# A change to a kernel

A Trainium2 kernel in raw Bass. Each change is traced through the code before it is run; then its result is given, and at the end why.

## The inputs

From the reference program:

~~~python
kernel_name = 'mk_conv_preact_d2_conv_nhwc256_r4_9e721c'
~~~

The reference program's inputs, by name, type and shape:

~~~text
x: float32 [8, 32, 32, 64]
L0_conv_wg: float32 [3, 3, 64]
L0_conv_wg1: float32 [3, 3, 64]
L0_conv_g_gamma: float32 [64]
L0_conv_g_beta: float32 [64]
L0_conv_g_mean: float32 [64]
L0_conv_g_var: float32 [64]
L0_conv_g1_gamma: float32 [64]
L0_conv_g1_beta: float32 [64]
L0_conv_g1_mean: float32 [64]
L0_conv_g1_var: float32 [64]
L0_conv_out_gamma: float32 [64]
L0_conv_out_beta: float32 [64]
L0_conv_out_mean: float32 [64]
L0_conv_out_var: float32 [64]
L1_conv_w_offset: float32 [3, 3, 64, 27]
L1_conv_b_offset: float32 [27]
L1_conv_filt: float32 [64, 64, 3, 3]
~~~

## The kernel

This version passes the check below. Parts that the changes do not touch are left out, as marked.

~~~python
import concourse.bass as bass
from concourse import mybir
from contextlib import ExitStack
import numpy as np
B, H, W, C = 8, 32, 32, 64
P = 128
UNITS = B
SIDES = P // H
WS = W // SIDES
WC = WS * C
GROUP_SIZE = 2
GROUPS = C // GROUP_SIZE
K2 = 9
OFFS = 3 * K2
DT, BN_EPS, GN_EPS = 0.2, 0.001, 1e-05
STEPS = 5
NDIR = 5
# ... lines 18 to 23 left out
PAIRS = WS // 2
# ... lines 25 to 32 left out
RING = 4
# ... lines 34 to 39 left out
C_MASK = len(NAMES) * P
C_BASE = C_MASK + C
C_ALL = C_BASE + WS * 2 * K2
CONST_PARTS = ((0, PLACE["diff"]), (PLACE["diff"], PLACE["smooth"]), (PLACE["smooth"], PLACE["minus"]),
               (PLACE["minus"], C_MASK), (C_MASK, C_ALL))
EYE, DIFF, SMOOTH, SHIFTS, PLACES = range(len(CONST_PARTS))
# ... lines 46 to 55 left out
OWN, TO_RIGHT, TO_BELOW, TO_LEFT, TO_ABOVE = range(NDIR)
TURNED_COEF = {"O": OWN, "R": TO_LEFT, "U": TO_BELOW, "L": TO_RIGHT, "B": TO_ABOVE, "C": NDIR, "F": NDIR + 1}
AT_Y = 3 * C + 2 * WC + H
AT_RIGHT, AT_BELOW = (C, AT_Y), (AT_Y, C)
AT_LEFT, AT_ABOVE = (2 * C + WC, AT_Y + WC), (AT_Y + WC, 2 * C + WC)
AT_OWN = AT_Y + 2 * WC + H
# ... lines 62 to 103 stand in the diff
copy1@15 tC+3 copy0@16 copy1@16 copy0@17 relu+3 copy1@17 copy0@18 copy1@18 squares2+3 squares1+4 root2+3
copy0@19 haloc+3 copy1@19 main2+3 root1+4 main1+4 sig+3 cb0+4 gxs+4 copy0@20 gys+4 copy1@20 log+4 gate0+4 cb1+4
exp+4 copy0@21 dcopy+4 c0+4 copy1@21 gate1+4 pcopy+4 copy0@22 edgec+4 copy1@22 tR+4 copy0@23 tL+4 tU+4 tB+4 tO+4
tF+4 copy1@23 tC+4 copy0@24 copy1@24 copy0@25 relu+4 copy1@25 copy0@26 copy1@26 squares2+4 squares1+5 root2+4
copy0@27 haloc+4 copy1@27 main2+4 root1+5 main1+5 sig+4 cb0+5 gxs+5 copy0@28 gys+5 copy1@28 log+5 gate0+5 cb1+5
exp+5 copy0@29 dcopy+5 c0+5 copy1@29 gate1+5 pcopy+5 copy0@30 edgec+5 copy1@30 tR+5 copy0@31 tL+5 tU+5 tB+5 tO+5
tF+5 copy1@31 tC+5 copy0@32 copy1@32 copy0@33 relu+5 copy1@33 copy0@34 copy1@34 squares2+5 squares1+6 root2+5
copy0@35 haloc+5 copy1@35 main2+5 root1+6 main1+6 sig+5 cb0+6 gxs+6 copy0@36 gys+6 copy1@36 log+6 gate0+6 cb1+6
exp+6 copy0@37 dcopy+6 c0+6 copy1@37 gate1+6 pcopy+6 copy0@38 edgec+6 copy1@38 tR+6 copy0@39 tL+6 tU+6 tB+6 tO+6
tF+6 copy1@39 tC+6 copy0@40 copy1@40 copy0@41 relu+6 copy1@41 copy0@42 copy1@42 squares2+6 squares1+7 root2+6
copy0@43 haloc+6 copy1@43 main2+6 root1+7 main1+7 sig+6 cb0+7 gxs+7 copy0@44 gys+7 copy1@44 log+7 gate0+7 cb1+7
exp+7 copy0@45 dcopy+7 c0+7 copy1@45 gate1+7 pcopy+7 copy0@46 edgec+7 copy1@46 tR+7 copy0@47 tL+7 tU+7 tB+7 tO+7
tF+7 copy1@47 tC+7 copy0@48 copy1@48 copy0@49 relu+7 copy1@49 copy0@50 copy1@50 squares2+7 root2+7 copy0@51
haloc+7 copy1@51 main2+7 sig+7 copy0@52 copy1@52 copy0@53 copy1@53 copy0@54 copy1@54 copy0@55 copy1@55 copy0@56
# ... lines 118 to 127 stand in the diff
conv0b+2 conv0+2 filt@4 flip0@5 conv1a+2 conv1b+2 flip1@5 conv1+2 filt@5 flip0@6 edge+2 own+2 flip1@6 fR+2
filt@6 flip0@7 stx0+2 sty0+2 fL+2 fU+2 sto0+2 fB+2 stx1+2 fO+2 sty1+2 fF+2 flip1@7 sto1+2 fC+2 filt@7 flip0@8
stx2+2 sty2+2 sto2+2 flip1@8 stx3+2 sty3+2 filt@8 sto3+2 sum1+3 flip0@9 stx4+2 sty4+2 sto4+2 flip1@9 back+2
filt@9 flip0@10 sum2+2 flip1@10 filt@10 sq2+2 flip0@11 sq1+3 halo+2 flip1@11 turn2+2 filt@11 off+2 turn+3 gx+3
init+3 row+2 flip0@12 gy+3 conv0a+3 flip1@12 conv0b+3 conv0+3 filt@12 flip0@13 conv1a+3 conv1b+3 flip1@13
conv1+3 filt@13 flip0@14 edge+3 own+3 flip1@14 fR+3 filt@14 flip0@15 stx0+3 sty0+3 fL+3 fU+3 sto0+3 fB+3 stx1+3
fO+3 sty1+3 fF+3 flip1@15 sto1+3 fC+3 filt@15 flip0@16 stx2+3 sty2+3 sto2+3 flip1@16 stx3+3 sty3+3 filt@16
sto3+3 sum1+4 flip0@17 stx4+3 sty4+3 sto4+3 flip1@17 back+3 filt@17 flip0@18 sum2+3 flip1@18 filt@18 sq2+3
# ... lines 136 to 161 left out
FILLS = {"sum1": [("sum1", 0, "dve", "mean1")],
# ... lines 163 to 166 left out
         "conv0": [("conv0", 5, "act", "gate0")],
         "conv1": [("conv1", 5, "act", "gate1")],
         "own": [("own", 1, "dve", "coef0")],
         "edge": [("edge", 5, "act", "edgec")],
         "fR": [("tR", 5, "act", "tR")],
         "fL": [("tL", 5, "act", "tL")],
         "fF": [("tF", 5, "act", "tF")],
         "fC": [("tC", 5, "act", "tC")],
         "fU": [("tU", 0, "act", "tU")],
         "fB": [("tB", 0, "act", "tB")],
         "fO": [("tO", 1, "act", "tO")],
         "sum2": [("sum2", 3, "dve", "mean2")],
         "sq2": [("sq2", 2, "dve", "var2")],
         "halo": [("halo", 3, "act", "haloc")],
         "turn2": [("main2", 2, "act", "main2"), ("edges2", 3, "dve", "edges2")],
         "off": [("off", 3, "act", "sig")],
         "row": [("row", 2, "dve", "rowc")]}
FIRST_FILLS = {"turn": [("main1", 5, "act", "main1"), ("edges1", 6, "dve", "edges1")],
# ... lines 185 to 191 stand in the diff
PLAN = [(u,) + fill for name, u in PE_ORDER
        for fill in (u == 0 and FIRST_FILLS.get(name) or FILLS.get(name, []))]
AT = {fill[:2]: n for n, fill in enumerate(PLAN)}
EMPTIED = {}
for engine, order in (("act", ACT_ORDER), ("dve", DVE_ORDER)):
    when = {piece: n for n, piece in enumerate(order)}
    mine = sorted((when[f[4], f[0]], n) for n, f in enumerate(PLAN) if f[3] == engine)
    for count, (_, n) in enumerate(mine):
        EMPTIED[PLAN[n][:2]] = (engine, count + 1)
def build_program(nc, x_in, taps_in, offw_in, filt_in, offb_in, const_in, out_dram):
    f32, u32 = mybir.dt.float32, mybir.dt.uint32
    ALU, ACT, AX = mybir.AluOpType, mybir.ActivationFunctionType, mybir.AxisListType
    table = nc.dram_tensor("table", [ENTRIES, ENTRY], f32, kind="Internal").ap()
    table_y = table.rearrange("(b y x) e -> b y x e", b=B, y=TY)
    with ExitStack() as ctx:
        def sb(name, shape, dt=f32):
            return ctx.enter_context(nc.sbuf_tensor(name, shape, dt))
        def sem(name):
            return ctx.enter_context(nc.semaphore(name))
# ... lines 211 to 213 left out
        same_c = const[:, C_MASK:C_MASK + C]
# ... lines 215 to 217 left out
        ones = sb("ones", [P, P])
# ... lines 219 to 227 left out
        x1 = [x_ring[u % RING] for u in range(UNITS)]
        xc2 = sb("xc2", [P, WC])
        squares2 = sb("squares2", [P, WC])
        xn = sb("xn", [P, WC])
# ... lines 232 to 238 left out
        xc, squares = (p_arr, xc2), (r_arr, squares2)
        y_T = squares2[:, :]
        d_arr = sb("d_arr", [P, WC])
        c0 = sb("c0", [P, WC])
        force = sb("force", [P, WC])
        edge = sb("edge", [P, 2 * C])
        sum_x, dif_x = c0[:, 0:WC - 2 * C], force[:, 0:WC - 2 * C]
        coef = sb("coef", [P, NDIR, WC])
# ... lines 247 to 253 stand in the diff
        scalars = sb("scalars", [P, 4])
        one, b_const, log_const, minus_one = (scalars[:, i:i + 1] for i in range(4))
        unused = sb("unused", [P, UNUSED])
        pos = sb("pos", [P, WS * 2 * K2])
        low = sb("low", [P, WS * 2 * K2])
# ... lines 259 to 265 left out
        own_0, own_x = pixels[:, 0, 0:2, :], pixels[:, 1, 0:2, :]
# ... lines 267 to 270 left out
        banks = ctx.enter_context(nc.psum_tensor("banks", [P, 8, WC], f32))
# ... lines 272 to 278 left out
        s_const = [sem(f"const_in{i}") for i in range(len(CONST_PARTS))]
        s_taps, s_offw, s_filt, s_offb = (
            sem(n) for n in ("taps_in", "offw_in", "filt_in", "offb_in"))
        s_x = [sem(f"x_in{u}") for u in range(UNITS)]
        s_ones = sem("ones_set")
# ... lines 284 to 293 left out
        s_preset_bank = sem("bank_written_once")
# ... lines 295 to 298 left out
        s_full = sem("bank_full")
        s_act = sem("bank_emptied_by_act")
        s_dve = sem("bank_emptied_by_dve")
        s_rows = [[sem(f"row_{what}{i}_ready") for i in (1, 2)] for what in ("sums", "squares")]
        s_square = [sem(f"squares{i}_ready") for i in (1, 2)]
        s_sd = [sem(f"sd{i}_ready") for i in (1, 2)]
        s_xn = sem("xn_ready")
# ... lines 306 to 313 left out
        s_edge_rows = sem("moved_edge_rows_ready")
        s_d = sem("d_copied")
        s_c0 = sem("c0_ready")
        s_edge = sem("edge_ready")
        s_coef = sem("coefficients_ready")
# ... lines 319 to 325 stand in the diff
        s_prod = sem("products_ready")
        s_h = sem("h_ready")
        s_y = sem("y_scaled")
        s_back = sem("y_turned_back")
        s_layer = sem("layer_added")
# ... lines 331 to 351 left out
        def bank(u, what):
            return banks[:, PLAN[AT[u, what]][2], :]
        def full(u, what):
            return AT[u, what] + 1
        def emptied(u, what):
            engine, count = EMPTIED[u, what]
            return {"act": s_act, "dve": s_dve}[engine], count
        def turned_free(engine, u, what):
            if u:
                engine.wait_ge(s_full, full(u - 1, {"1": "conv1", "2": "off"}[what[-1]]))
# ... lines 362 to 369 left out
        def source(m):
            return banks[:, (3, 2)[m % 2], :]
# ... lines 372 to 375 left out
        EDGE = slice(H, 2 * P - H)
        EDGE_T = slice(LEFT * P + H, (RIGHT + 1) * P - H)
# ... lines 378 to 383 left out
        def load_side(engine, u, i):
            engine.dma_start(x1[u][i * H:(i + 1) * H, :],
                             x_in[u * H:(u + 1) * H, i * WC:(i + 1) * WC]).then_inc(s_x[u], 16)
        def store_sides(engine, u, first, cols, sides):
            for s in sides:
                at = s * WC + first * C
                engine.dma_start(out_dram[u * H:(u + 1) * H, at:at + cols * C],
                                 x1[u][s * H:(s + 1) * H, first * C:(first + cols) * C]).then_inc(s_store, 16)
# ... lines 392 to 401 left out
        def _(sp):
            def load_const(i):
                a, b = CONST_PARTS[i]
                sp.dma_start(const[:, a:b], const_in[:, a:b]).then_inc(s_const[i], 16)
# ... lines 406 to 428 left out
            def write_table(u):
                sp.wait_ge(*emptied(u, "halo"))
# ... lines 431 to 434 left out
            def fetch_far(u, first, last):
                if first == 0:
                    sp.wait_ge(s_table, 16 * TABLE_DMAS * (u + 1))
                    sp.wait_ge(*emptied(u, "row"))
# ... lines 439 to 450 left out
            for u in range(UNITS):
# ... lines 452 to 454 left out
                for g in range(GROUPS_U):
# ... lines 456 to 460 left out
                    if g == 0 and RING <= u + RING - 1 < UNITS:
                        sp.wait_ge(s_store, 16 * SIDES * (u * GROUPS_U + 1))
# ... lines 463 to 466 left out
            sp.wait_ge(s_store, 16 * SIDES * (UNITS * GROUPS_U + 1))
# ... lines 468 to 475 left out
        own_0 = own_0.rearrange("p a (w c) -> p (a w) c", c=C)
        own_x = own_x.rearrange("p a (w c) -> p (a w) c", c=C)
        @block.gpsimd
        def _(pool):
            def first_own_sums():
                gx, gy = wc(gates[:, 0, :]), wc(gates[:, 1, :])
                pool.wait_ge(*emptied(0, "conv0"))
                pool.tensor_tensor(own_x[:, 1:WS - 1, :], gx[:, 2:WS, :], gx[:, 0:WS - 2, :], ALU.subtract).then_inc(s_pool_own, 1)
                pool.wait_ge(*emptied(0, "conv1"))
                pool.tensor_tensor(own_0[:, :, 1:C - 1], gy[:, :, 2:C], gy[:, :, 0:C - 2], ALU.subtract).then_inc(s_pool_own, 1)
                pool.tensor_tensor(own_0[:, :, 0:1], gy[:, :, 1:2], gy[:, :, C - 1:C], ALU.subtract).then_inc(s_pool_own, 1)
# ... lines 487 to 492 stand in the diff
            ins.then_inc(s_scalars, 1)
            pool.memset(xT[:, :, :, :].rearrange("p i d n -> p (i d n)"), 0.0)
            pool.memset(xn2[:, 0, :], 0.0)
            for at in (0, C + WC, 2 * C + 2 * WC):
# ... lines 497 to 513 left out
                        ).then_inc(arrived(col, k), 16)
        @block.vector
        def _(dve):
            steps = [0]
            def seq(ins):
# ... lines 519 to 535 stand in the diff
                    dve.wait_ge((s_xn, s_xn2)[i], u)
                dve.wait_ge(s_full, full(u, f"sum{which}"))
                dve.tensor_tensor(grouped(xc[i][:, :]), grouped(x1[u][:, :]),
                                  per_group(bank(u, f"sum{which}")[:, 0:GROUPS], WS), ALU.subtract).then_inc(s_dve, 1)
            def variance(u, which):
                dve.wait_ge(s_full, full(u, f"sq{which}"))
                dve.tensor_scalar(gve[which - 1][:, :], bank(u, f"sq{which}")[:, 0:GROUPS], GN_EPS, None, ALU.add)\
                   .then_inc(s_dve, 1)
            def scale(u, which, dst):
                i = which - 1
# ... lines 546 to 552 left out
            def set_constants():
                dve.memset(ones[:, :], 1.0 / (H * W * GROUP_SIZE)).then_inc(s_ones, 1)
# ... lines 555 to 574 left out
            def gate_shifts():
                dve.wait_ge(s_const[PLACES], 16)
# ... lines 577 to 579 left out
            def conv_weights():
                dve.wait_ge(s_const[PLACES], 16)
# ... lines 582 to 586 left out
            def differences():
                dve.wait_ge(s_xn, 1)
                dve.tensor_tensor(sum_x, xn[:, 2 * C:], xn[:, 0:WC - 2 * C], ALU.add).then_inc(s_dif, 1)
                dve.tensor_tensor(dif_x, xn[:, 2 * C:], xn[:, 0:WC - 2 * C], ALU.subtract).then_inc(s_dif, 1)
            def turned_edges(u, what):
                dve.wait_ge(s_full, full(u, what))
# ... lines 593 to 595 left out
                for dh in ROW_ORDER:
                    ins = dve.tensor_copy(*shifted_rows(rows(xT[:, int(what[-1]) - 1, dh, EDGE_T]), rows(bank(u, what)[:, EDGE]), dh))
                    ins.then_inc(s_dve if dh == ROW_ORDER[-1] else s_edge_rows, 1)
# ... lines 599 to 608 left out
            def force_term(u):
                dve.wait_ge(s_d, u + 1)
                if u:
                    dve.wait_ge(s_h, u * STEPS)
                else:
                    dve.wait_ge(s_full, full(u, "gx"))
                dve.tensor_tensor(force[:, :], dp, xn[:, :], ALU.mult).then_inc(s_force, 1)
            def gate_term(u, i):
                dve.wait_ge(*emptied(u, f"conv{i}"))
                dve.wait_ge(s_d, u + 1)
# ... lines 619 to 639 left out
                dve.tensor_tensor(below[:, :, C - 1:C], q[:, :, 0:1], dy[:, :, 0:1], ALU.subtract)
                dve.tensor_tensor(up[:, :, 1:C], q[:, :, 0:C - 1], dy[:, :, 0:C - 1], ALU.add)
                dve.tensor_tensor(up[:, :, 0:1], q[:, :, C - 1:C], dy[:, :, C - 1:C], ALU.add).then_inc(s_coef, 1)
            def own_coefficient(u):
                dve.wait_ge(s_full, full(u, "own"))
# ... lines 645 to 658 stand in the diff
                dve.wait_ge(s_full, full(u, "own"))
                dve.wait_ge(s_d, u + 1)
                if u:
                    dve.wait_ge(s_h, STEPS * u)
                else:
                    first_rims()
                dve.scalar_tensor_tensor(own_prod, own_of(u), 6.0, d_arr[:, :], ALU.add, ALU.mult).then_inc(s_first, 1)
# ... lines 666 to 677 left out
            def seed(u, m):
                n = u * STEPS + m
                dve.wait_ge(s_c0, u + 1)
                if m % 2 == 0:
                    dve.wait_ge(*emptied(u, "tC"))
                dve.wait_ge(s_prod, 5 * n)
                if u == 0:
                    dve.tensor_tensor(target(m), (c0[:, :], c0_T)[1 - m % 2], target(m), ALU.mult).then_inc(s_seeded, 1)
                    return
                if m % 2 == 0:
                    dve.wait_ge(*emptied(u, "tF"))
                seq(dve.tensor_tensor(target(m), (c0[:, :], c0_T)[1 - m % 2], target(m), ALU.mult))
                dve.tensor_tensor(target(m), (force[:, :], force_T)[1 - m % 2], target(m), ALU.add).then_inc(s_seeded, 1)
            def products_x(u, m):
# ... lines 692 to 694 left out
                else:
                    dve.wait_ge(s_init, u + 1)
                    dve.wait_ge(s_edge, u + 1)
                    dve.wait_ge(*emptied(u, "edge"))
                    if u == 0:
                        dve.wait_ge(s_setup, 1)
                if m % 2:
                    for what in "RL":
                        dve.wait_ge(*emptied(u, "t" + what))
# ... lines 704 to 706 left out
                ins = dve.tensor_tensor(prod[:, right:right + WC], k[:, TO_RIGHT * WC:(TO_RIGHT + 1) * WC], h, ALU.mult)
                if odd:
                    first, far = P - H, WC - 2 * P + H
                    ins = dve.tensor_tensor(both(right - H, left + WC - right + H, [1, H]),
                                            two_of(k, TO_RIGHT * WC + first, gap + far, [1, H]), two_of(h, first, far, [1, H]),
                                            ALU.mult)
                ins.then_inc(s_prod, 1)
            def products_y(u, m):
# ... lines 715 to 718 left out
                if odd:
                    for what in "UB":
                        dve.wait_ge(*emptied(u, "t" + what))
# ... lines 722 to 730 left out
            def own_product(u, m):
                h = source(m)
                if m == 0:
                    dve.wait_ge(s_init, u + 1)
# ... lines 735 to 737 left out
                if m % 2:
                    dve.wait_ge(*emptied(u, "tO"))
                dve.tensor_tensor(own_prod, coefficients(m)[:, 0:WC], h, ALU.mult).then_inc(s_prod, 1)
            def final_add(u):
                dve.wait_ge(s_back, u + 1)
                dve.tensor_tensor(x1[u][:, :], banks[:, 3, :], x1[u][:, :], ALU.add).then_inc(s_layer, 1)
# ... lines 744 to 748 left out
            def positions(u, what, first, last):
# ... lines 750 to 754 left out
                else:
                    done = u + 2 if u else 1
                    if u == 0:
                        dve.wait_ge(s_const[PLACES], 16)
                    else:
                        dve.wait_ge(s_corners, u)
                dve.wait_ge(s_full, full(u, what))
# ... lines 762 to 772 left out
            def far_addresses(u):
                dve.wait_ge(s_full, full(u, "row"))
# ... lines 775 to 777 left out
                dve.tensor_scalar(far_at[0:n, u % 2, :], bank(u, "row")[0:n, 0:P], float(u * TY * TX + LO * TX + LO),
                                  4.0 * ENTRY, ALU.add, ALU.mult).then_inc(s_dve, 1)
            def corner_weights(u):
                dy, dx = wo(ps)[:, :, 0:K2], wo(ps)[:, :, K2:2 * K2]
                corner = corner_w[:, u % 2, :, :].rearrange("p w (k j) -> p w k j", j=4)
                dve.wait_ge(*emptied(u, "off"))
# ... lines 784 to 818 left out
            def weigh(col, weights, a, b, entries):
                return dve.tensor_tensor(weighted[:, col % 2, :, a:b, :].rearrange("p q k c -> p k q c"),
                                         entries.rearrange("p k (q c) -> p k q c", c=C),
                                         weights[:, a:b, :].unsqueeze(3).to_broadcast([P, b - a, 4, C]), ALU.mult)
            set_constants()
# ... lines 824 to 833 stand in the diff
                    bn_shifts()
                elif name == "bnpc":
                    gate_taps()
                elif name == "shw":
                    gate_shifts()
# ... lines 839 to 850 left out
                elif name == "scale1":
                    if n:
                        dve.wait_ge(s_init, n)
                        dve.wait_ge(s_force, n)
                    scale(n, 1, grouped(xn[:, :])).then_inc(s_xn, 1)
# ... lines 856 to 906 left out
        def _(act):
            steps = [0]
            def seq(ins):
                steps[0] += 1
                ins.then_inc(s_a, 1)
                act.wait_ge(s_a, steps[0])
# ... lines 913 to 927 left out
            def turned_main(u, what):
                act.wait_ge(s_full, full(u, what))
# ... lines 930 to 932 left out
                for dh in ROW_ORDER:
                    ins = act.activation(*shifted_rows(rows(xT[:, int(what[-1]) - 1, dh, 0:PAIRS * P]), rows(bank(u, what)), dh),
                                         ACT.Copy)
                    ins.then_inc(s_act if dh == ROW_ORDER[-1] else s_main_rows, 1)
            def gate_half(u, i):
                act.wait_ge(s_full, full(u, f"conv{i}"))
                act.activation(gates[:, i, :], bank(u, f"conv{i}"), ACT.Relu).then_inc(s_act, 1)
            def preset_gate(u, g):
                act.wait_ge(s_bias, 1)
                if u == 0 and g == 1:
                    act.wait_ge(s_preset_bank, 1)
                else:
                    act.wait_ge(*emptied(u, ("main1", "conv0")[g]))
                act.activation(wc(bank(u, f"conv{g}")), every_col(bias[:, g, :], WS), ACT.Copy).then_inc(s_preset[g], 1)
            def turned_coefficient(u, what):
                act.wait_ge(s_full, full(u, "t" + what))
# ... lines 949 to 954 left out
                act.activation(coef_T[:, TURNED_COEF[what], :], bank(u, "t" + what), ACT.Copy).then_inc(s_act, 1)
            def normed_output(u):
                act.wait_ge(s_h, (u + 1) * STEPS)
                act.wait_ge(s_bn_out, 1)
                act.activation(y_T, target(0), ACT.Relu, bias=bn_shift[:, 2:3], scale=bn_scale[:, 2:3]).then_inc(s_y, 1)
            def copy_part(col, r):
# ... lines 961 to 964 left out
                act.activation(sampled_T[:, col % 2, a * P:b * P], turned[:, 0:(b - a) * P], ACT.Copy).then_inc(s_sT, 1)
# ... lines 966 to 971 left out
            for name, n in ACT_ORDER:
# ... lines 973 to 979 left out
                elif name == "gxs":
                    act.wait_ge(s_full, full(n, "gx"))
                    seq(act.activation(b_sq, b_sq, ACT.Square, scale=0.5))
                    act.activation(t_arr, b_sq, ACT.Identity, bias=b_const, scale=2.5).then_inc(s_b, 1)
                elif name == "gys":
                    act.wait_ge(s_full, full(n, "gy"))
# ... lines 986 to 995 left out
                elif name == "dcopy":
                    act.wait_ge(s_dp, n + 1)
                    act.activation(d_arr[:, :], dp, ACT.Copy).then_inc(s_d, 1)
                elif name == "c0":
                    act.wait_ge(s_d, n + 1)
                    if n:
                        act.wait_ge(s_seeded, n * (STEPS - 1))
                    else:
                        act.wait_ge(s_full, full(n, "gy"))
                    act.activation(c0[:, :], d_arr[:, :], ACT.Identity, bias=minus_one, scale=5.0).then_inc(s_c0, 1)
                elif name == "pcopy":
                    act.wait_ge(*emptied(n, "conv1" if n else "conv0"))
                    act.wait_ge(s_p, n + 1)
                    act.activation(p_ps, p_arr[:, :], ACT.Copy).then_inc(s_p_ps, 1)
                elif name == "edgec":
                    act.wait_ge(s_full, full(n, "edge"))
                    act.activation(coef[:, TO_RIGHT, WC - C:WC], bank(n, "edge")[:, 0:C], ACT.Copy)
                    act.activation(coef[:, TO_LEFT, 0:C], bank(n, "edge")[:, C:2 * C], ACT.Copy).then_inc(s_act, 1)
                elif name == "biasc":
                    act.wait_ge(s_full, full(0, "bias"))
                    act.activation(bias[:, :, :].rearrange("p g c -> p (g c)"), bank(0, "bias")[:, 0:2 * C], ACT.Copy)\
# ... lines 1017 to 1022 stand in the diff
                    turned_coefficient(n, name[1])
                elif name == "relu":
                    normed_output(n)
                elif name == "haloc":
                    act.wait_ge(s_full, full(n, "halo"))
                    act.activation(xn2[:, WS + 1, :], bank(n, "halo")[:, 0:C], ACT.Copy).then_inc(s_act, 1)
                elif name == "sig":
# ... lines 1030 to 1035 left out
                elif name == "sides":
                    act.wait_ge(*emptied(n, "halo"))
# ... lines 1038 to 1046 left out
        def _(pe):
            def wait_bank_empty(u, what):
                n = AT[u, what]
                before = [f for f in PLAN[:n] if f[2] == PLAN[n][2]]
                if before and before[-1][3]:
                    pe.wait_ge(*emptied(*before[-1][:2]))
            def mm(dst, lhsT, rhs, start=False, stop=False):
# ... lines 1054 to 1062 stand in the diff
                    ins = flip(bank(u, main)[:, i * P:(i + 1) * P], src[:, i * P:(i + 1) * P], eye, i == 0)
                ins.then_inc(s_full, 1)
                wait_bank_empty(u, edges)
                flip(bank(u, edges)[:, 0:P], src[:, (PAIRS - 1) * P:PAIRS * P], M["prev"])
                flip(bank(u, edges)[:, P:2 * P], src[:, 0:P], M["next"]).then_inc(s_full, 1)
            x, last = xn[:, :], WC - C
            inner = slice(C, WC - C)
            def first_gradient_x(u):
                wait_bank_empty(u, "gx")
# ... lines 1072 to 1079 left out
                mm(dst[:, last:], M["smooth_at_right"], x[:, last - C:last], stop=True).then_inc(s_full, 1)
            def first_gradient_y(u):
                wait_bank_empty(u, "gy")
# ... lines 1083 to 1091 left out
                mm(dst[:, inner], M["diff"], sum_x, stop=True).then_inc(s_full, 1)
            def gradient_x(u):
                wait_bank_empty(u, "gx")
# ... lines 1095 to 1100 left out
                mm(dst[:, last:], M["smooth_at_right"], x[:, last - C:last], stop=True).then_inc(s_full, 1)
            def gradient_y(u):
                wait_bank_empty(u, "gy")
# ... lines 1104 to 1110 left out
                mm(dst[:, last:], M["diff_at_right"], x[:, last - C:last], stop=True).then_inc(s_full, 1)
            def spread(dst, moved, w3, width, first, last, stop):
                reach = {slot: {LEFT: -2, RIGHT: WS}.get(slot, 2 * slot) - 1 for slot in SLOT_ORDER}
                slots = [slot for slot in SLOT_ORDER if reach[slot] < last and reach[slot] + 4 > first]
                for slot in slots:
                    at = reach[slot]
                    a, b = max(at, first), min(at + 4, last)
                    ins = mm(dst[:, a * width:b * width], moved[:, slot * P:(slot + 1) * P],
# ... lines 1119 to 1124 left out
            def moved_rows(u, which, i):
                if i < 2:
                    order = [p for p in DVE_ORDER if p[0] in ("edges1", "edges2")]
                    pe.wait_ge(s_edge_rows, 2 * order.index((f"edges{which}", u)) + i + 1)
                    order = [p for p in ACT_ORDER if p[0] in ("main1", "main2")]
                    pe.wait_ge(s_main_rows, 2 * order.index((f"main{which}", u)) + i + 1)
                else:
                    pe.wait_ge(*emptied(u, f"edges{which}"))
                    pe.wait_ge(*emptied(u, f"main{which}"))
            def depthwise(u, g, i):
# ... lines 1135 to 1139 left out
                ins = spread(dst, xT[:, 0, dh, :], conv_w[:, g, dh, :], C, 0, WS, i == 2)
                if i == 2:
                    ins.then_inc(s_full, 1)
            def offsets(u, what, first, last):
# ... lines 1144 to 1147 left out
                for i, dh in enumerate(ROW_ORDER):
                    moved_rows(u, 2, i)
                    ins = spread(dst, xT[:, 1, dh, :], off_w[:, dh, :], OFFS, first, last, i == 2)
                ins.then_inc(s_full, 1)
            def own_rims(u):
                pe.wait_ge(s_gated, 2 * u + 2)
                pe.wait_ge(s_force, u + 1)
                pe.wait_ge(*emptied(u, "conv0"))
                gx, dst = wc(gates[:, 0, :]), bank(u, "own")
# ... lines 1157 to 1159 left out
                mm(dst[:, C:2 * C], minus, gx[:, WS - 2, :], stop=True).then_inc(s_full, 1)
            def own_sums(u):
                pe.wait_ge(s_gated, 2 * u + 2)
                pe.wait_ge(s_force, u + 1)
                pe.wait_ge(*emptied(u, "conv0"))
                pe.wait_ge(*emptied(u, "conv1"))
                gx, gy, dst = wc(gates[:, 0, :]), wc(gates[:, 1, :]), wc(bank(u, "own"))
# ... lines 1167 to 1173 left out
                mm(dst[:, :, 0:1], minus, gy[:, :, C - 1:C], stop=True).then_inc(s_full, 1)
            def edges(u):
                pe.wait_ge(s_edge, u + 1)
                mm(bank(u, "edge")[:, 0:C], M["next"], edge[:, 0:C], True)
                mm(bank(u, "edge")[:, C:2 * C], M["prev"], edge[:, C:2 * C], stop=True).then_inc(s_full, 1)
            def turn_coefficient(u, what):
                if what in "RL":
                    pe.wait_ge(*emptied(u, "edge"))
# ... lines 1182 to 1188 stand in the diff
                    pe.wait_ge(s_force, u + 1)
                wait_bank_empty(u, "t" + what)
                src = {"C": c0[:, :], "F": force[:, :]}.get(what)
                if src is None:
                    src = coef[:, TURNED_COEF[what], :]
                for j in range(PAIRS):
                    ins = flip(pair(bank(u, "t" + what), PAIRS - 1 - j), pair(src, j), eye, j == 0)
                ins.then_inc(s_full, 1)
# ... lines 1197 to 1204 left out
            def step_x(u, m):
# ... lines 1206 to 1209 left out
                elif u:
                    pe.wait_ge(*emptied(u - 1, "row"))
# ... lines 1212 to 1231 left out
            def first_force(m):
                pe.wait_ge(s_seeded, m)
                if m % 2:
                    pe.wait_ge(*emptied(0, "tF"))
# ... lines 1236 to 1245 left out
            def step_own(u, m):
                product_ready(u, m, 5)
                for j in range(PAIRS):
                    ins = add(pair(target(m), PAIRS - 1 - j), cells(AT_OWN + j * P), eye)
                ins.then_inc(s_h, 1)
            def far_rows(u):
                pe.wait_ge(s_index, u + 2)
                at, n = (FAR_W + 1) * K2 - FAR_TAPS[u], FAR_TAPS[u]
                mm(bank(u, "row")[0:n, 0:P], entries[:, at:at + n], eye, True, True).then_inc(s_full, 1)
            def turn_back(u):
                pe.wait_ge(s_y, u + 1)
                for j in range(PAIRS):
                    ins = flip(pair(banks[:, 3, :], j), pair(y_T, PAIRS - 1 - j), eye, j == 0)
                ins.then_inc(s_back, 1)
            def flips(col, r):
# ... lines 1261 to 1265 left out
                for k in range(a, b):
# ... lines 1267 to 1269 left out
                    for q in range(4):
                        ins = flip(turned[:, (k - a) * P:(k - a + 1) * P],
                                   weighted[:, col % 2, q, 2 * k:2 * k + 2, :].rearrange("p k c -> p (k c)"),
                                   eye, q == 0, q == 3)
                ins.then_inc(s_part, 1)
            def filtered(col):
# ... lines 1276 to 1279 left out
                for k in range(TAP_PAIRS):
                    ins = mm(out_ps[big % 2][:, j * C:(j + 1) * C], sampled_T[:, col % 2, k * P:(k + 1) * P],
                             filt[:, k, :], k == 0, k == TAP_PAIRS - 1)
                ins.then_inc(s_out, 1)
            for name, n in PE_ORDER:
                if name == "sum1":
                    if n == 0:
                        pe.wait_ge(s_ones, 1)
                        warm_up(WARM_UP[0])
# ... lines 1289 to 1303 stand in the diff
                    pe.wait_ge(s_xn, n + 1)
                    if n == 0:
                        pe.wait_ge(s_const[EYE], 16)
                    turn(n, "main1", "edges1", xn[:, :])
                elif name == "gx":
                    if n == 0:
                        pe.wait_ge(s_const[SMOOTH], 16)
                    (gradient_x if n else first_gradient_x)(n)
                elif name == "gy":
                    if n == 0:
                        pe.wait_ge(s_const[DIFF], 16)
                    (gradient_y if n else first_gradient_y)(n)
                elif name[:4] == "conv":
                    if (name, n) == ("conv0a", 0):
                        pe.wait_ge(s_conv_w, 1)
                    depthwise(n, int(name[4]), "ab".find(name[5:]) if name[5:] else 2)
                elif name == "own":
                    if n == 0:
# ... lines 1322 to 1331 stand in the diff
                    edges(n)
                elif name == "biasm":
                    pe.wait_ge(s_shift_w, 1)
                    mm(bank(0, "bias")[:, 0:2 * C], ones[:, :], shift_w[:, :, :].rearrange("p g c -> p (g c)"), True, True)\
                      .then_inc(s_full, 1)
# ... lines 1337 to 1344 left out
                elif name[:-1] == "sto":
                    step_own(n, int(name[-1]))
                elif name == "back":
                    turn_back(n)
                elif name == "row":
# ... lines 1350 to 1356 stand in the diff
                    mm(bank(n, "halo")[:, 0:C], M["halo"], xn2[:, 1, :], True, True).then_inc(s_full, 1)
                elif name == "turn2":
                    turn(n, "main2", "edges2", xn2_own())
                elif name == "offa":
                    pe.wait_ge(s_offw, 16)
# ... lines 1362 to 1373 left out
def constants():
# ... lines 1375 to 1384 left out
    diff, smooth = below - above, below + 2 * same_row + above
# ... lines 1386 to 1416 left out
    both = np.stack([even, odd], 0)
# ... lines 1418 to 1446 left out
~~~

## The check

Each version is built for the chip and then run in the instruction-level simulator with its race detector on. The run must end, and the outputs must be finite and agree with the reference within bounds. A version can fail by a data race, a semaphore race, a deadlock, NaN or inf, wrong values, a read of memory that it has not written, or a refusal by the build. The simulator fills memory that was never written with NaN and refuses most reads of bytes that still belong to an earlier tile. The race detector takes semaphore waits and drains, with what follows from them, as order. Queue order serves between TensorE's matmuls and transposes, except in the row-tile case below; on another engine it does not order a compute instruction's write after an earlier compute instruction's read, whatever the distance. It also counts as data races, when nothing orders them, two engines on one PSUM bank and 32-partition quadrant, reads included; two matmuls from different row tiles of one tiling mode into one bank and quadrant; and two Pool instructions in which different Q7 cores both read or both write the same 16 partitions, the cores being counted from each operand's start partition. A wait on an engine's compute instruction covers its earlier compute instructions. Most reads of SBUF or PSUM bytes last written under another tensor's name are refused, padding included.

## Change 1, to the kernel above

~~~diff
--- before.py
+++ after.py
@@ -62,42 +62,42 @@
 PROD_ALL = AT_OWN + WC
 DVE_PIECES = """
 rows1+0 mean1+0 bnpa+0 rowsq1+0 bnpb+0 var1+0 bnpc+0 shw+0 scale1+0 dif+0 cells+0 edges1+0 bnout+0 den+0 diff+0
-force+0 dgx+0 coefx+0 dgy+0 px0+0 coefy+0 py0+0 vown+0 prod0+0 coef0+0 seed1+0 px1+0 py1+0 prod1+0 seed2+0 px2+0
-py2+0 prod2+0 seed3+0 px3+0 py3+0 prod3+0 seed4+0 px4+0 py4+0 prod4+0 rows1+1 mean1+1 final+0 rows2+0 mean2+0
-rowsq2+0 var2+0 scale2+0 rowsq1+1 edges2+0 samp0+0 var1+1 scale1+1 samp1+0 edges1+1 samp2+0 rowc+0 den+1 diff+1
-dgx+1 force+1 coefx+1 dgy+1 coefy+1 px0+1 py0+1 vown+1 prod0+1 seed1+1 coef0+1 rows1+2 px1+1 py1+1 prod1+1 px2+1
-seed2+1 mult@0 py2+1 prod2+1 seed3+1 px3+1 py3+1 prod3+1 mult@1 px4+1 seed4+1 py4+1 prod4+1 mult@2 final+1
-rows2+1 mult@3 mean2+1 mean1+2 rowsq2+1 rowsq1+2 var2+1 scale2+1 var1+2 edges2+1 add@0 scale1+2 samp1+1 mult@4
+force+0 dgx+0 coefx+0 dgy+0 px0+0 coefy+0 py0+0 vown+0 prod0+0 seed1+0 px1+0 py1+0 prod1+0 seed2+0 px2+0 py2+0
+prod2+0 seed3+0 px3+0 py3+0 prod3+0 seed4+0 px4+0 py4+0 prod4+0 rows1+1 mean1+1 rows2+0 final+0 mean2+0 rowsq2+0
+var2+0 scale2+0 rowsq1+1 edges2+0 samp0+0 var1+1 scale1+1 samp1+0 edges1+1 samp2+0 rowc+0 den+1 diff+1 dgx+1
+force+1 coefx+1 dgy+1 coefy+1 px0+1 py0+1 vown+1 prod0+1 seed1+1 coef0+1 rows1+2 px1+1 py1+1 prod1+1 px2+1
+seed2+1 mult@0 py2+1 prod2+1 seed3+1 px3+1 py3+1 prod3+1 mult@1 px4+1 seed4+1 py4+1 prod4+1 mult@2 rows2+1
+final+1 mult@3 mean2+1 mean1+2 rowsq2+1 rowsq1+2 var2+1 scale2+1 var1+2 edges2+1 add@0 scale1+2 samp1+1 mult@4
 edges1+2 samp2+1 rowc+1 mult@5 den+2 mult@6 diff+2 dgx+2 force+2 mult@7 coefx+2 dgy+2 coefy+2 px0+2 py0+2 vown+2
 prod0+2 seed1+2 coef0+2 mult@8 px1+2 py1+2 prod1+2 px2+2 seed2+2 py2+2 prod2+2 seed3+2 rows1+3 px3+2 add@1 py3+2
-prod3+2 mult@9 px4+2 seed4+2 py4+2 prod4+2 mult@10 final+2 rows2+2 mult@11 mean2+2 mean1+3 rowsq2+2 rowsq1+3
+prod3+2 mult@9 px4+2 seed4+2 py4+2 prod4+2 mult@10 rows2+2 final+2 mult@11 mean2+2 mean1+3 rowsq2+2 rowsq1+3
 var2+2 scale2+2 var1+3 edges2+2 add@2 scale1+3 samp1+2 mult@12 edges1+3 samp2+2 rowc+2 mult@13 den+3 mult@14
 diff+3 dgx+3 force+3 mult@15 coefx+3 dgy+3 coefy+3 px0+3 py0+3 vown+3 prod0+3 seed1+3 coef0+3 mult@16 px1+3
 py1+3 prod1+3 px2+3 seed2+3 py2+3 prod2+3 seed3+3 rows1+4 px3+3 add@3 py3+3 prod3+3 mult@17 px4+3 seed4+3 py4+3
-prod4+3 mult@18 final+3 rows2+3 mult@19 mean2+3 mean1+4 rowsq2+3 rowsq1+4 var2+3 scale2+3 var1+4 edges2+3 add@4
+prod4+3 mult@18 rows2+3 final+3 mult@19 mean2+3 mean1+4 rowsq2+3 rowsq1+4 var2+3 scale2+3 var1+4 edges2+3 add@4
 scale1+4 samp1+3 mult@20 edges1+4 samp2+3 rowc+3 mult@21 den+4 mult@22 diff+4 dgx+4 force+4 mult@23 coefx+4
 dgy+4 coefy+4 px0+4 py0+4 vown+4 prod0+4 seed1+4 coef0+4 mult@24 px1+4 py1+4 prod1+4 px2+4 seed2+4 py2+4 prod2+4
-seed3+4 rows1+5 px3+4 add@5 py3+4 prod3+4 mult@25 px4+4 seed4+4 py4+4 prod4+4 mult@26 final+4 rows2+4 mult@27
+seed3+4 rows1+5 px3+4 add@5 py3+4 prod3+4 mult@25 px4+4 seed4+4 py4+4 prod4+4 mult@26 rows2+4 final+4 mult@27
 mean2+4 mean1+5 rowsq2+4 rowsq1+5 var2+4 scale2+4 var1+5 edges2+4 add@6 scale1+5 samp1+4 mult@28 edges1+5
 samp2+4 rowc+4 mult@29 den+5 mult@30 diff+5 dgx+5 force+5 mult@31 coefx+5 dgy+5 coefy+5 px0+5 py0+5 vown+5
 prod0+5 seed1+5 coef0+5 mult@32 px1+5 py1+5 prod1+5 px2+5 seed2+5 py2+5 prod2+5 seed3+5 rows1+6 px3+5 add@7
-py3+5 prod3+5 mult@33 px4+5 seed4+5 py4+5 prod4+5 mult@34 final+5 rows2+5 mult@35 mean2+5 mean1+6 rowsq2+5
+py3+5 prod3+5 mult@33 px4+5 seed4+5 py4+5 prod4+5 mult@34 rows2+5 final+5 mult@35 mean2+5 mean1+6 rowsq2+5
 rowsq1+6 var2+5 scale2+5 var1+6 edges2+5 add@8 scale1+6 samp1+5 mult@36 edges1+6 samp2+5 rowc+5 mult@37 den+6
 mult@38 diff+6 dgx+6 force+6 mult@39 coefx+6 dgy+6 coefy+6 px0+6 py0+6 vown+6 prod0+6 seed1+6 coef0+6 mult@40
 px1+6 py1+6 prod1+6 px2+6 seed2+6 py2+6 prod2+6 seed3+6 rows1+7 px3+6 add@9 py3+6 prod3+6 mult@41 px4+6 seed4+6
-py4+6 prod4+6 mult@42 final+6 rows2+6 mult@43 mean2+6 mean1+7 rowsq2+6 rowsq1+7 var2+6 scale2+6 var1+7 edges2+6
+py4+6 prod4+6 mult@42 rows2+6 final+6 mult@43 mean2+6 mean1+7 rowsq2+6 rowsq1+7 var2+6 scale2+6 var1+7 edges2+6
 add@10 scale1+7 samp1+6 mult@44 edges1+7 samp2+6 rowc+6 mult@45 den+7 mult@46 diff+7 dgx+7 force+7 mult@47
 coefx+7 dgy+7 coefy+7 px0+7 py0+7 vown+7 prod0+7 seed1+7 coef0+7 mult@48 px1+7 py1+7 prod1+7 px2+7 seed2+7 py2+7
-prod2+7 seed3+7 px3+7 add@11 py3+7 prod3+7 mult@49 px4+7 seed4+7 py4+7 prod4+7 mult@50 final+7 rows2+7 mult@51
+prod2+7 seed3+7 px3+7 add@11 py3+7 prod3+7 mult@49 px4+7 seed4+7 py4+7 prod4+7 mult@50 rows2+7 final+7 mult@51
 mean2+7 rowsq2+7 var2+7 scale2+7 edges2+7 mult@52 add@12 samp1+7 samp2+7 rowc+7 mult@53 mult@54 mult@55 mult@56
 add@13 mult@57 mult@58 mult@59 add@14 mult@60 mult@61 mult@62 mult@63 add@15"""
 ACT_PIECES = """
-squares1+0 root1+0 biasc+0 cb1+0 main1+0 gxs+0 cb0+0 gys+0 log+0 exp+0 dcopy+0 c0+0 gate0+0 pcopy+0 gate1+0
-edgec+0 tF+0 tL+0 tR+0 tC+0 tB+0 tU+0 tO+0 relu+0 squares1+1 squares2+0 root2+0 haloc+0 main2+0 sides+0 root1+1
-sig+0 main1+1 cb0+1 gys+1 gxs+1 log+1 gate0+1 cb1+1 exp+1 dcopy+1 c0+1 gate1+1 pcopy+1 edgec+1 tR+1 tL+1 tU+1
-tB+1 tO+1 tF+1 tC+1 copy0@0 copy1@0 copy0@1 relu+1 copy1@1 copy0@2 copy1@2 squares2+1 squares1+2 root2+1 copy0@3
-haloc+1 copy1@3 main2+1 root1+2 main1+2 sig+1 cb0+2 gxs+2 copy0@4 gys+2 copy1@4 log+2 gate0+2 cb1+2 exp+2
-copy0@5 dcopy+2 c0+2 copy1@5 gate1+2 pcopy+2 copy0@6 edgec+2 copy1@6 tR+2 copy0@7 tL+2 tU+2 tB+2 tO+2 tF+2
+squares1+0 root1+0 biasc+0 cb1+0 main1+0 gxs+0 cb0+0 gys+0 log+0 exp+0 dcopy+0 c0+0 gate0+0 pcopy+0 init+0
+gate1+0 edgec+0 tF+0 tL+0 tR+0 tC+0 tB+0 tU+0 tO+0 relu+0 squares1+1 squares2+0 root2+0 haloc+0 main2+0 sides+0
+root1+1 sig+0 main1+1 cb0+1 gys+1 gxs+1 log+1 gate0+1 cb1+1 exp+1 dcopy+1 c0+1 gate1+1 pcopy+1 edgec+1 tR+1 tL+1
+tU+1 tB+1 tO+1 tF+1 tC+1 copy0@0 copy1@0 copy0@1 relu+1 copy1@1 copy0@2 copy1@2 squares2+1 squares1+2 root2+1
+copy0@3 haloc+1 copy1@3 main2+1 root1+2 main1+2 sig+1 cb0+2 gxs+2 copy0@4 gys+2 copy1@4 log+2 gate0+2 cb1+2
+exp+2 copy0@5 dcopy+2 c0+2 copy1@5 gate1+2 pcopy+2 copy0@6 edgec+2 copy1@6 tR+2 copy0@7 tL+2 tU+2 tB+2 tO+2 tF+2
 copy1@7 tC+2 copy0@8 copy1@8 copy0@9 relu+2 copy1@9 copy0@10 copy1@10 squares2+2 squares1+3 root2+2 copy0@11
 haloc+2 copy1@11 main2+2 root1+3 main1+3 sig+2 cb0+3 gxs+3 copy0@12 gys+3 copy1@12 log+3 gate0+3 cb1+3 exp+3
 copy0@13 dcopy+3 c0+3 copy1@13 gate1+3 pcopy+3 copy0@14 edgec+3 copy1@14 tR+3 copy0@15 tL+3 tU+3 tB+3 tO+3 tF+3
@@ -118,10 +118,10 @@
 copy1@56 copy0@57 copy1@57 copy0@58 copy1@58 copy0@59 copy1@59 copy0@60 copy1@60 copy0@61 copy1@61 copy0@62
 copy1@62 copy0@63 copy1@63"""
 PE_PIECES = """
-sum1+0 sq1+0 biasm+0 turn+0 gx+0 gy+0 conv0a+0 conv0b+0 conv1a+0 conv0+0 conv1b+0 conv1+0 init+0 edge+0 fF+0
-fL+0 own+0 stx0+0 fR+0 fC+0 fB+0 sty0+0 fU+0 sto0+0 fO+0 stf1+0 stx1+0 sty1+0 sto1+0 stf2+0 stx2+0 sty2+0 sto2+0
-stf3+0 stx3+0 sty3+0 sto3+0 stf4+0 stx4+0 sty4+0 sto4+0 sum1+1 back+0 sum2+0 sq2+0 halo+0 turn2+0 offa+0 sq1+1
-off+0 turn+1 gy+1 row+0 conv0a+1 gx+1 conv0b+1 conv0+1 init+1 conv1a+1 conv1b+1 conv1+1 edge+1 own+1 fR+1 stx0+1
+sum1+0 sq1+0 biasm+0 turn+0 gx+0 gy+0 conv0a+0 conv0b+0 conv1a+0 conv0+0 conv1b+0 conv1+0 edge+0 fF+0 fL+0 own+0
+stx0+0 fR+0 fC+0 fB+0 sty0+0 fU+0 sto0+0 fO+0 stf1+0 stx1+0 sty1+0 sto1+0 stf2+0 stx2+0 sty2+0 sto2+0 stf3+0
+stx3+0 sty3+0 sto3+0 stf4+0 stx4+0 sty4+0 sto4+0 sum1+1 back+0 sum2+0 sq2+0 halo+0 turn2+0 offa+0 sq1+1 off+0
+turn+1 gy+1 row+0 conv0a+1 gx+1 conv0b+1 conv0+1 init+1 conv1a+1 conv1b+1 conv1+1 edge+1 own+1 fR+1 stx0+1
 sty0+1 fL+1 fU+1 sto0+1 fB+1 stx1+1 fO+1 sty1+1 fF+1 sto1+1 fC+1 sum1+2 stx2+1 flip0@0 sty2+1 sto2+1 flip1@0
 stx3+1 sty3+1 filt@0 sto3+1 flip0@1 stx4+1 sty4+1 sto4+1 flip1@1 back+1 filt@1 flip0@2 sum2+1 flip1@2 filt@2
 sq2+1 flip0@3 sq1+2 halo+1 flip1@3 turn2+1 filt@3 off+1 turn+2 gx+2 init+2 row+1 flip0@4 gy+2 conv0a+2 flip1@4
@@ -185,7 +185,7 @@
                "offa": [("offa", 4, "act", "sig")],
                "biasm": [("bias", 2, "act", "biasc")],
                "conv1": [("conv1", 4, "act", "gate1")],
-               "own": [("own", 1, "dve", "coef0")],
+               "own": [("own", 1, "dve", "vown")],
                "fF": [("tF", 6, "act", "tF")],
                "fR": [("tR", 6, "act", "tR")],
                "fB": [("tB", 4, "act", "tB")]}
@@ -247,7 +247,10 @@
         coef_T = sb("coef_T", [P, NDIR + 2, WC])
         c0_T, force_T = coef_T[:, NDIR, :], coef_T[:, NDIR + 1, :]
         prod = sb("prod", [P, PROD_ALL])
-        row_sums = [[sb(f"row_{what}{i}", [P, GROUPS]) for i in (1, 2)] for what in ("sums", "squares")]
+        image_sums = [sb(f"image_sums{i}", [P, GROUPS]) for i in range(2)]
+        out_sum = sb("out_sum", [P, 1])
+        out_sums = sb("out_sums", [P, C])
+        row_squares = [sb(f"row_squares{i}", [P, GROUPS]) for i in (1, 2)]
         gve = [sb(f"gve{i}", [P, GROUPS]) for i in (1, 2)]
         grstd = [sb(f"grstd{i}", [P, GROUPS]) for i in (1, 2)]
         gtmp = [sb(f"gtmp{i}", [P, GROUPS]) for i in (1, 2)]
@@ -319,7 +322,7 @@
         s_force = sem("force_ready")
         s_pool_own = sem("own_sums_of_image_0_by_step")
         s_own = sem("own_sums_of_image_0_ready")
-        s_rim = sem("rims_of_own_sums_added")
+        s_own_coef = sem("own_coefficient_of_image_0_ready")
         s_gated = sem("gates_times_d_ready")
         s_init = sem("h_set")
         s_seeded = sem("target_seeded")
@@ -487,6 +490,10 @@
                 pool.tensor_tensor(own_0[:, :, C - 1:C], gy[:, :, 0:1], gy[:, :, C - 2:C - 1], ALU.subtract).then_inc(s_pool_own, 1)
                 pool.wait_ge(s_pool_own, 4)
                 pool.tensor_tensor(own_0[:, 1:WS - 1, :], own_0[:, 1:WS - 1, :], own_x[:, 1:WS - 1, :], ALU.add).then_inc(s_own, 1)
+                pool.wait_ge(*emptied(0, "own"))
+                pool.wait_ge(s_d, 1)
+                pool.tensor_tensor(coef[:, OWN, :], own_0.rearrange("p w c -> p (w c)"), d_arr[:, :], ALU.mult)\
+                    .then_inc(s_own_coef, 1)
             pool.memset(corner_w[:, :, :, :].rearrange("p t w k -> p (t w k)")[:, 0:ENTRY], 0.0).then_inc(s_zeros, 1)
             for tile, value in ((one, 1.0), (b_const, 3.5), (log_const, -0.4), (minus_one, -1.0)):
                 ins = pool.memset(tile, value)
@@ -519,17 +526,22 @@
                 steps[0] += 1
                 ins.then_inc(s_v, 1)
                 dve.wait_ge(s_v, steps[0])
-            def sum_rows(u, which, what):
-                i = which - 1
-                if what == 0 and which == 1:
-                    dve.wait_ge(s_x[u], 16 * SIDES)
-                elif what == 0:
-                    dve.wait_ge(s_layer, u + 1)
-                else:
-                    dve.wait_ge(s_square[i], u + 1)
-                data = x1[u] if what == 0 else squares[i]
-                dve.tensor_reduce(row_sums[what][i][:, :], data[:, :].rearrange("p (w g j) -> p g w j", g=GROUPS, j=GROUP_SIZE),
-                                  AX.XY, ALU.add).then_inc(s_rows[what][i], 1)
+            def rows_by_group(dst, data):
+                return dve.tensor_reduce(dst, data.rearrange("p (w g j) -> p g w j", g=GROUPS, j=GROUP_SIZE), AX.XY, ALU.add)
+            def sum_rows(u):
+                dve.wait_ge(s_x[u], 16 * SIDES)
+                if u >= 2:
+                    dve.wait_ge(s_full, full(u - 2, "sum2"))
+                rows_by_group(image_sums[u % 2][:, :], x1[u][:, :]).then_inc(s_rows[0][0], 1)
+            def sum_output(u):
+                dve.wait_ge(s_y, u + 1)
+                if u:
+                    dve.wait_ge(s_full, full(u - 1, "sum2"))
+                seq(dve.tensor_reduce(out_sum[:, :], y_T, AX.X, ALU.add))
+                dve.tensor_scalar(out_sums[:, :], same_c, out_sum[:, 0:1], None, ALU.mult).then_inc(s_rows[0][1], 1)
+            def sum_squares(u, which):
+                dve.wait_ge(s_square[which - 1], u + 1)
+                rows_by_group(row_squares[which - 1][:, :], squares[which - 1][:, :]).then_inc(s_rows[1][which - 1], 1)
             def centre(u, which):
                 i = which - 1
                 if u:
@@ -645,14 +657,14 @@
                 dve.wait_ge(s_d, u + 1)
                 if u:
                     dve.wait_ge(s_prod, 5 * STEPS * u)
-                dve.tensor_tensor(coef[:, OWN, :], own_of(u), d_arr[:, :], ALU.mult).then_inc(s_dve, 1)
+                dve.tensor_tensor(coef[:, OWN, :], bank(u, "own"), d_arr[:, :], ALU.mult).then_inc(s_dve, 1)
             def first_rims():
                 dve.wait_ge(s_own, 1)
                 dve.wait_ge(s_full, full(0, "own"))
                 rims = own_0[:, 0:WS:WS - 1, :]
                 dve.tensor_tensor(rims, bank(0, "own")[:, 0:2 * C].rearrange("p (s c) -> p s c", c=C), rims, ALU.add)\
-                   .then_inc(s_rim, 1)
-                dve.wait_ge(s_rim, 1)
+                   .then_inc(s_dve, 1)
+                dve.wait_ge(*emptied(0, "own"))
             def own_of(u):
                 return bank(u, "own") if u else own_0.rearrange("p w c -> p (w c)")
             def first_own_factor(u):
@@ -824,10 +836,12 @@
             for name, n in DVE_ORDER:
                 if name == "mean1":
                     centre(n, 1)
-                elif name in ("rows1", "rows2"):
-                    sum_rows(n, int(name[-1]), 0)
+                elif name == "rows1":
+                    sum_rows(n)
+                elif name == "rows2":
+                    sum_output(n)
                 elif name in ("rowsq1", "rowsq2"):
-                    sum_rows(n, int(name[-1]), 1)
+                    sum_squares(n, int(name[-1]))
                 elif name == "bnpa":
                     bn_scales()
                 elif name == "bnpb":
@@ -1017,6 +1031,10 @@
                        .then_inc(s_act, 1)
                     act.wait_ge(*emptied(0, "bias"))
                     act.activation(unused[:, 0:1], one, ACT.Copy).then_inc(s_bias, 1)
+                elif name == "init":
+                    act.wait_ge(s_xn, 1)
+                    act.wait_ge(s_preset_bank, 1)
+                    act.activation(source(0), xn[:, :], ACT.Copy).then_inc(s_init, 1)
                 elif name in ("cb0", "cb1"):
                     preset_gate(n, int(name[-1]))
                 elif name[0] == "t":
@@ -1054,9 +1072,11 @@
                 return pe.matmul(dst, lhsT, rhs, start=start, stop=stop, skip_group_check=True)
             def flip(dst, data, moved, start=True, stop=True):
                 return pe.matmul(dst, data, moved, start=start, stop=stop, is_transpose=True, skip_group_check=True)
-            def group_sum(u, what, sums):
+            def group_sum(u, what, *sums):
                 wait_bank_empty(u, what)
-                mm(bank(u, what)[:, 0:GROUPS], ones[:, :], sums[:, :], True, True).then_inc(s_full, 1)
+                for i, by_group in enumerate(sums):
+                    ins = mm(bank(u, what)[:, 0:GROUPS], ones[:, :], by_group, i == 0, i == len(sums) - 1)
+                ins.then_inc(s_full, 1)
             def turn(u, main, edges, src):
                 wait_bank_empty(u, main)
                 for i in range(PAIRS):
@@ -1182,7 +1202,10 @@
                 elif what in "UB":
                     pe.wait_ge(s_coef, u + 1)
                 elif what == "O":
-                    pe.wait_ge(*emptied(u, "own"))
+                    if u:
+                        pe.wait_ge(*emptied(u, "own"))
+                    else:
+                        pe.wait_ge(s_own_coef, 1)
                 elif what == "C":
                     pe.wait_ge(s_c0, u + 1)
                 else:
@@ -1289,15 +1312,17 @@
                     else:
                         pe.wait_ge(s_coef, n)
                     pe.wait_ge(s_rows[0][0], n + 1)
-                    group_sum(n, "sum1", row_sums[0][0])
+                    group_sum(n, "sum1", image_sums[n % 2][:, :])
                     if n == 0:
                         pe.wait_ge(s_x[0], 16 * SIDES)
-                        mm(bank(0, "conv1"), ones[:, :], x1[0][:, :], True, True).then_inc(s_preset_bank, 1)
+                        for of_engine in (bank(0, "conv1"), source(0)):
+                            ins = mm(of_engine, ones[:, :], x1[0][:, :], True, True)
+                        ins.then_inc(s_preset_bank, 1)
                         warm_up(WARM_UP[1])
                 elif name in ("sq1", "sq2"):
                     i = int(name[-1]) - 1
                     pe.wait_ge(s_rows[1][i], n + 1)
-                    group_sum(n, name, row_sums[1][i])
+                    group_sum(n, name, row_squares[i][:, :])
                     if (name, n) == ("sq1", 0):
                         warm_up(WARM_UP[2])
                 elif name == "turn":
@@ -1322,10 +1347,7 @@
                         pe.wait_ge(s_const[SHIFTS], 16)
                     (own_sums if n else own_rims)(n)
                 elif name == "init":
-                    if n:
-                        pe.wait_ge(*emptied(n - 1, "off"))
-                    else:
-                        pe.wait_ge(s_const[EYE], 16)
+                    pe.wait_ge(*emptied(n - 1, "off"))
                     pe.wait_ge(s_xn, n + 1)
                     mm(source(0), eye, xn[:, :], True, True).then_inc(s_init, 1)
                 elif name == "edge":
@@ -1350,7 +1372,7 @@
                     far_rows(n)
                 elif name == "sum2":
                     pe.wait_ge(s_rows[0][1], n + 1)
-                    group_sum(n, "sum2", row_sums[0][1])
+                    group_sum(n, "sum2", image_sums[n % 2][:, :], out_sums[:, 0:C:2], out_sums[:, 1:C:2])
                 elif name == "halo":
                     pe.wait_ge(s_xn2, n + 1)
                     wait_bank_empty(n, "halo")
~~~

### Trace

1. Hunks in order.
 - DVE_PIECES: `coef0+0` goes, and every `final+n rows2+n` becomes `rows2+n final+n`.
 - ACT_PIECES: `init+0` is added between `pcopy+0` and `gate1+0`.
 - PE_PIECES: `init+0` goes.
 - FIRST_FILLS: "own" of image 0 (bank 1) is now emptied by `vown`.
 - Buffers: `image_sums` x2, `out_sum`, `out_sums` and `row_squares` replace `row_sums`.
 - Semaphores: `s_rim` goes, `s_own_coef` comes.
 - Pool: one product is added, writing `coef[:, OWN, :]` for image 0.
 - DVE: `sum_rows` is split into `sum_rows`, `sum_output` and `sum_squares`; `own_coefficient` reads the bank; `first_rims` increments `s_dve`.
 - ACT: `init` writes `source(0)`, bank 3.
 - PE: `group_sum` takes several operands; the preset also writes `source(0)`; `turn_coefficient` "O" waits on `s_own_coef`; `init` loses its n = 0 branch; `sum2` sums three operands.

2. `vown` as emptier. EMPTIED looks up `when["vown", 0]`, and `vown+0` is in the DVE list. `first_rims` now ends `.then_inc(s_dve, 1)` and then waits `emptied(0, "own")`. The count is the rank in DVE order, so the increment and the rank move together. The removed `coef0+0` carried exactly one `s_dve` increment, now carried by the rims. Consistent.

3. Pool product. It waits `emptied(0, "own")` (rims added, which in turn followed `s_own`) and `s_d >= 1`. Its inputs are `own_0` and `d_arr`, both in SBUF, and its output `coef[:, OWN, :]` is in SBUF too, so Pool touches no PSUM. All operands use the same 128 partitions, so each core stays on its own 16.
 The readers: PE `fO+0` waits `s_own_coef`. DVE `own_product(0, 1)` waits `emptied(0, "tO")`, which follows `fO`, so `m = 2` reading `coef` comes later still.
 The next writer is `coef0+1`, after `s_prod >= 25`, also past `tO+0`. The overwrite of `d_arr` by `dcopy+1` comes after `tO+0` on ACT, whose full wait covers Pool's read. Ordered.
 The call site of `first_own_sums` is left out; `vown+0` itself needs that function's `s_own`, and nothing printed shows a later Pool instruction that `vown+0` needs.

4. ACT `init+0`. It reads `xn` after `s_xn >= 1` and writes bank 3 after `s_preset_bank >= 1`. The preset loop writes `bank(0, "conv1")` (bank 4) and then `source(0)` (bank 3); the increment sits on the last matmul, whose wait covers the earlier one.
 Does bank 3 keep its written-bits for the later accumulation? The Trainium skill's PSUM page says ScalarE and VectorE writes leave the bits alone and that a `first_mm` matmul sets them for its columns. The preset covers all 512 columns. The printed image-0 fills before `stf1` sit in banks 0, 1, 2, 4, 5 and 6. The banks of sq1, gx, gy and the warm-up are left out, so this stays open.
 `px0+0` waits `s_init >= 1`, and `scale1+1` waits `s_init >= 1` before rewriting `xn`. PE's `init+1` waits `emptied(0, "off")`, far after, so the two increment sources of `s_init` do not compete.

5. `sum_output` arithmetic. `y_T` is [128, 512]: the partitions hold a column parity and a channel. `out_sum` is the sum over 512 positions. `out_sums = same_c * out_sum` spreads it to [128, 64], if `same_c` is the channel mask its name suggests; its construction is left out. Slices `0:C:2` and `1:C:2` are each 32 wide, matching GROUPS = 32 and the two channels of each group. Three matmuls with start at i = 0 accumulate the mean of x plus y. `final` gives x + y, so the mean is the intended one.
 RAW between the two DVE instructions: `seq` waits on `s_v`. Closed.

6. Reuse of the sums. `rows1+2` waits `full(0, "sum2")` before rewriting `image_sums[0]`. On PE, `sum2+0` needs `rows2+0`, which stands earlier in DVE order than `rows1+2`, so there is no cycle. `out_sums` of u = 1 waits `full(0, "sum2")`. `squares2` is rewritten only by squares of `xc2`, which follows `mean2` and so `sum2` and `rows2`; the exact ACT wait is left out.

7. The swap of `rows2` and `final`. Bank 3 around them: `turn_back` flips into `banks[:, 3, :]` and increments `s_back`. `final_add` waits `s_back >= u + 1` and reads `banks[:, 3, :]`. FILLS puts `("sum2", 3, "dve", "mean2")` in the same bank 3, and FIRST_FILLS has no "sum2" entry. Question: what keeps the `sum2` matmuls behind `final`'s read?
 Before the change, `sum_rows(u, 2, 0)` did `dve.wait_ge(s_layer, u + 1)`, and `final_add` increments `s_layer`. PE waited `s_rows[0][1]`, so `sum2` followed `final`.
 Now `sum_output` waits only `s_y >= u + 1` (and for u > 0 `full(u - 1, "sum2")`), then increments `s_rows[0][1]`. It stands before `final` in DVE order, and nothing in it mentions `s_layer`.

8. Image 0 by hand. ACT `relu+0` makes `s_y` = 1. PE `back+0` flips four pairs into bank 3, making `s_back` = 1. DVE `rows2+0` reduces `y_T`, multiplies and makes `s_rows[0][1]` = 1. DVE then starts `final+0`, which reads all 512 columns of bank 3.
 PE `sum2+0` waits `s_rows[0][1] >= 1`, already met, and then calls `wait_bank_empty(0, "sum2")`. That helper looks only at the last PLAN fill of bank 3 before this one; `back` is not in PLAN and `final` is no emptier, so no such wait names `final+0`. The fill, if any, belongs to an earlier stage whose emptier precedes `final+0`.
 The three matmuls then write columns 0:32 of bank 3 while `final+0` reads it. Neither waits on the other. Later images are the same: n = 1 runs `back+1`, then `flip`/`filt` pieces, then `sum2+1`, and n = 7 likewise; the intervening PE pieces do not wait on `s_layer` in any printed line, and the wait of `sum2` has moved for all of them.

9. Could another wait on PE cover `final+0`? Between `back+0` and `sum2+0` the PE list holds nothing. `sum1+1` stands before `back+0`, so it cannot depend on a later `final+0`, which needs `s_back`. The `sum2` branch holds only the `s_rows` wait. No path exists. The skill's PSUM page says TensorE writing and VectorE reading one bank and quadrant at once collide, so distinct columns would not help; here columns 0:32 are even the same bytes.

10. Weighing. The Pool product, the rims and the output sum close on printed waits; the written-bits of bank 3 rest partly on unseen banks. The unordered pair `sum2+0` write and `final+0` read of bank 3 is present on every schedule, since no semaphore links them. Wrong values could follow where group sums replace y in columns 0:32, but the detector should meet the race first. Forecast: a data race on bank 3 in image 0.

Verdict before the run: it fails with a data race (chance of passing: 4 in 100).

### Result

The version failed with a data race.

~~~text
PsumBankConflict: PSUM bank conflict (core 0): PE WRITE(banks) and the earlier DVE READ(banks) both use PSUM bank 3, partitions 0-31, and nothing orders them: the earlier instruction is DVE instruction #86 and engine PE is only synchronized with DVE instructions through #85.
Prior Instruction I-5408 : DVE TensorTensor wait:S[y_turned_back]>=1 out=[dt.float32@x1_0_set:[[512, 128], [1, 512]]] in=[dt.float32@banks_set+1536:[[4096, 128], [1, 512]], dt.float32@x1_0_set:[[512, 128], [1, 512]]] op=AluOpType.add  update:S[layer_added]++1
Current Instruction I-8520 :  PE Matmult wait:S[row_sums2_ready]>=1 out=[dt.float32@banks_set+1536:[[4096, 128], [1, 32]]] in=[dt.float32@image_sums0_set:[[32, 128], [1, 32]], dt.float32@ones_set:[[128, 128], [1, 128]]] start_tensor_calc=True stop_tensor_calc=False tile_size=(128, 128) tile_position=(0, 0) 
~~~

## Trying a fix

Steps 7 to 9 found this. The message's DVE #86 is `final+0` reading bank 3 (`banks_set+1536`), and its PE matmul is the first of `sum2+0`. PE knows DVE only through #85, `rows2+0`. The write must wait for `s_layer`, placed on PE so that `rows2` stays first.

~~~diff
--- before.py
+++ after.py
@@ -1373,4 +1373,5 @@
                 elif name == "sum2":
                     pe.wait_ge(s_rows[0][1], n + 1)
+                    pe.wait_ge(s_layer, n + 1)
                     group_sum(n, "sum2", image_sums[n % 2][:, :], out_sums[:, 0:C:2], out_sums[:, 1:C:2])
                 elif name == "halo":
~~~

`final` gives one `s_layer` increment per image, so `n + 1` names its own add. It needs only `back`, which precedes `sum2` on PE, so no cycle arises. The wait also restores the order of `final`'s write of `x1` before `mean2` reads it. The remaining risk is a later fault that the first one hid, in the left-out Pool gathers, the mask or the later images; the printed waits speak against one. Chance of passing: 91 in 100.

The patched version passed the check.

The run confirms that `s_layer` on PE orders `final`'s read of bank 3 before `sum2` for all images; the patched version was not run on a chip. This cures the fault: `rows2` still runs ahead of `final`, and the same wait again orders `final`'s write of `x1` before `mean2`. Given up is the overlap of the `sum2` matmuls with `final`.

## Why change 1 failed

The rule comes from the check and the Trainium skill's PSUM page: two engines must not use one bank and quadrant at once. Before the change, `dve.wait_ge(s_layer, u + 1)` in `sum_rows` put the increment that PE awaits after `final_add`, so a wait on a sum also protected the bank. On a chip an overlap raises `PSUM_COLLISION`, and a matmul landing first replaces columns still to be added.

The trace in hindsight. Steps 7 to 9 decided it, and they hold. Step 6 is wrong in one word: it says that only the squares of `xc2` rewrite `squares2`, but the next image's `relu` writes it too, through `y_T`; the verdict does not rest on that. Step 4 left the written-bits of bank 3 open because some fills are left out; the failing run does not settle that, but the patched version keeps the same `init` lines and passes. Step 5 took `same_c` from its name, and step 3 left the call site open. The trace did not ask whether `centre` for `mean2`, reading `x1` after `final`, had lost its `s_layer` order too. It had, and the wait on PE restores that order through `sum2`.

To carry over. When a reduction is rerouted so that it no longer depends on an earlier step's result, list everything the dropped semaphore wait also ordered, above all the reuse of a PSUM bank whose reader is not in the bank plan.
